# A change to a kernel

A Trainium2 kernel in raw Bass. Each change is traced through the code before it is run; then its result is given, and at the end why.

## The inputs

The reference program's inputs, by name, type and shape:

~~~text
r_dense_x: float32 [2048, 128]
ids: int32 [2048, 26]
tbl_0: float32 [1250, 128]
tbl_1: float32 [125000, 128]
tbl_2: float32 [1000, 128]
tbl_3: float32 [1000, 128]
tbl_4: float32 [12500, 128]
tbl_5: float32 [1250, 128]
tbl_6: float32 [12500, 128]
tbl_7: float32 [12500, 128]
tbl_8: float32 [1250, 128]
tbl_9: float32 [1250, 128]
tbl_10: float32 [12500, 128]
tbl_11: float32 [12500, 128]
tbl_12: float32 [1250, 128]
tbl_13: float32 [12500, 128]
tbl_14: float32 [1000, 128]
tbl_15: float32 [1000, 128]
tbl_16: float32 [12500, 128]
tbl_17: float32 [1000, 128]
tbl_18: float32 [12500, 128]
tbl_19: float32 [1250, 128]
tbl_20: float32 [1250, 128]
tbl_21: float32 [1250, 128]
tbl_22: float32 [1000, 128]
tbl_23: float32 [1000, 128]
tbl_24: float32 [1250, 128]
tbl_25: float32 [1000, 128]
W_top1: float32 [479, 512]
b_top1: float32 [512]
W_top2: float32 [512, 256]
b_top2: float32 [256]
W_top3: float32 [256, 1]
~~~

## The kernel

This version passes the check below. Parts that the changes do not touch are left out, as marked.

~~~python
from contextlib import ExitStack
import numpy as np
import concourse.bass as bass
from concourse import mybir
F32 = mybir.dt.float32
F32R = mybir.dt.float32r
I32 = mybir.dt.int32
ALU = mybir.AluOpType
ACT = mybir.ActivationFunctionType
P = 128
D = 128
TABLES = 26
F = TABLES + 1
HID1, HID2 = 512, 256
HALF = 2 * P
TILES, HALVES = 16, 8
VROWS, SPRAYED = 125, 112
CHUNKS = [8] * 8
KEPT = len(CHUNKS)
CHUNK_AT = [sum(CHUNKS[:n]) for n in range(KEPT + 1)]
UNIT = 2
UNITS = CHUNK_AT[KEPT] // UNIT
HOTS = 10
IDS = 3
PAIRS = (KEPT + 1) // 2
PAIR = [range(2 * p, min(2 * p + 2, KEPT)) for p in range(PAIRS)]
WHOLE_FIRST = 4
SPLIT_AT = {n: i for i, n in enumerate([*range(WHOLE_FIRST, KEPT), *range(WHOLE_FIRST)])}
SIZES = sorted(set(CHUNKS))
ROW_NO_AT = {n: sum(SIZES[:i]) for i, n in enumerate(SIZES)}
GATHERED = TABLES - KEPT
GROUPS = [range(f, min(f + 4, GATHERED)) for f in range(0, GATHERED, 4)]
TURNS = len(GROUPS)
ROWS = GATHERED + 12
FEATS = 2
FPAD = 32
FOUR = 3 * FPAD + F
BATCH = 8
BATCHES = 4
WIDTH = 3
RECTS = [(3, 5), (6, 8), (9, 11), (12, 14), (15, 18), (18, 20), (21, 24), (24, 26), (1, 2)]
RECT_AT = [sum(x[1] for x in RECTS[:n]) for n in range(len(RECTS))]
LAST_BY_SP = 6
ZP_CHUNKS = 4
PACK = 16 * len(RECTS)
OUTS = 7
def feat_turns():
    order = [("ids", 0, n) for n in range(PAIRS)]
    for n in range(PAIRS):
        order += [("pair", 0, n), ("tile", 0, n)]
    order += [("tile", 0, PAIRS), ("ids", 1, 0), ("ids", 1, 1)]
    for t in range(1, TILES):
        h = t // 2
        if t % 2 == 0:
            order += [("tile", t, 0), ("pair", h, 2), ("tile", t, 1), ("ids", h + 1, 0), ("ids", h + 1, 1),
                      ("pair", h, 3), ("tile", t, 2), ("tile", t, 3), ("tile", t, 4)]
        elif h + 1 < HALVES:
            order += [("tile", t, 0), ("tile", t, 1), ("ids", h + 1, 2), ("pair", h + 1, 0), ("tile", t, 2),
                      ("ids", h + 1, 3), ("pair", h + 1, 1), ("tile", t, 3), ("tile", t, 4)]
        else:
            order += [("tile", t, n) for n in range(TURNS)]
    return {x: n for n, x in enumerate(x for x in order if x[0] == "tile" or x[1] < HALVES)}
FEAT_AT = feat_turns()
def units_before(h, n):
    return UNITS * h + CHUNK_AT[n] // UNIT
# ... lines 66 to 70 left out
def bass_dlrm_tower(nc, dense_t, ids_gathered, ids_kept, gathered, kept, w1, b1, w2, b2, w3, out):
    with ExitStack() as ctx:
        def sb(name, shape, dt=F32):
            return ctx.enter_context(nc.sbuf_tensor(name, shape, dt))
        def lo(name, shape):
            at = (nc.sbuf_base + 31) // 32 * 32
            part = ctx.enter_context(nc.sbuf_tensor(name, shape, F32R, align_bytes=32))
            return part, nc.alloc_sbuf_tensor_at(f"{name}_before", shape, F32, offset=at)
        def pb(name, shape):
            return ctx.enter_context(nc.psum_tensor(name, shape, F32))
        def sem(name):
            return ctx.enter_context(nc.semaphore(name))
# ... lines 83 to 85 left out
        table_lo, table = lo("table_lo", [VROWS, CHUNK_AT[KEPT], D])
        ids_now = sb("ids_now", [P, TILES, GATHERED], I32)
        rows = sb("rows", [P, ROWS, D])
        ids_few = sb("ids_few", [PAIRS, 2, HALF], I32)
        ids_few_no = sb("ids_few_no", [P, 2, HALF], F32R)
        ids_all = sb("ids_all", [P, IDS, 2, HALF])
        hot = sb("hot", [P, HOTS, UNIT, HALF], F32R)
        dense = sb("dense", [P, HALF])
        feat = [sb(f"feat{i}", [P, P * FPAD]) for i in range(FEATS)]
        stage = sb("stage", [P, KEPT, P])
        z = sb("z", [P, TABLES, P])
        zp_hi = sb("zp_hi", [P, ZP_CHUNKS, HALF], F32R)
        zp_lo, zp = zip(*[lo(f"zp_lo{i}", [P, ZP_CHUNKS, HALF]) for i in range(2)])
        w1_hi = sb("w1_hi", [P, ZP_CHUNKS, HID1], F32R)
        w1_lo, w1_sb = lo("w1_lo", [P, ZP_CHUNKS, HID1])
        w2_hi = sb("w2_hi", [P, HID1 // P, HID2], F32R)
# ... lines 102 to 105 left out
        hid1_hi = sb("hid1_hi", [P, HID1 // P, HALF], F32R)
        hid1_lo, hid1 = lo("hid1_lo", [P, HID1 // P, HALF])
        hid2 = sb("hid2", [P, HID2 // P, HALF])
        y = sb("y", [1, HALF])
        ps_feat = [pb(f"ps_feat{i}", [P, 512]) for i in range(2)]
        ps_gram = [pb(f"ps_gram{i}", [P, BATCH, P]) for i in range(2)]
        ps_mlp = [pb(f"ps_mlp{i}", [P, 512]) for i in range(2)]
        constants_set = sem("constants_set")
        ident_ready = sem("ident_ready")
        row_no_ready = sem("row_no_ready")
        pads_ready = sem("pads_ready")
        weights_landed = sem("weights_landed")
        biases_landed = sem("biases_landed")
        weights_hi, weights_split = sem("weights_hi"), sem("weights_split")
# ... lines 120 to 123 left out
        ids_few_landed, ids_few_ready = sem("ids_few_landed"), sem("ids_few_ready")
        ids_spread = sem("ids_spread")
# ... lines 126 to 128 left out
        unstaged = sem("unstaged")
        gram_done = sem("gram_done")
        z_by_act, z_by_dve = sem("z_by_act"), sem("z_by_dve")
        packed = [sem(f"packed{i}") for i in range(4)]
        packed_dense = [sem(f"packed_dense{i}") for i in range(2)]
        zp_hi_ready, zp_lo_ready = sem("zp_hi_ready"), sem("zp_lo_ready")
        hid1_hi_ready, hid1_lo_ready = sem("hid1_hi_ready"), sem("hid1_lo_ready")
        mlp_done, mlp_copied = sem("mlp_done"), sem("mlp_copied")
        y_written = sem("y_written")
        block = ctx.enter_context(nc.Block())
        def mlp_bank(at):
            n = at - OUTS * (HALVES - 1)
            return ps_feat[n - 2] if n in (2, 3) else ps_mlp[at % 2]
        def feature(t, first, stop):
            return feat[t % FEATS][:].rearrange("d (c j f) -> d f j c", j=4, f=FPAD)[:, first:stop, :, :]
        def by_group(x):
            return x.rearrange("d f (j c) -> d f j c", j=4)
        def load_table(eng, n):
            x = kept[n].rearrange("(p c) d -> p (c d)", c=CHUNKS[n])
            for rows_of in (slice(0, SPRAYED), slice(SPRAYED, VROWS)):
                eng.dma_start(table[rows_of, CHUNK_AT[n]:CHUNK_AT[n + 1], :].rearrange("p c d -> p (c d)"),
                              x[rows_of, :]).then_inc(table_landed[n], 16)
        def pack_rects(eng, t, rects):
            h, q = t // 2, 32 * (t % 4)
            eng.wait_ge(z_by_act, BATCHES * (t + 1))
            eng.wait_ge(z_by_dve, BATCHES * (t + 1))
            for i in rects:
                (g, height), at = RECTS[i], RECT_AT[i]
                eng.dma_start(zp[h % 2][at:at + height, 0:WIDTH, P * (t % 2):P * (t % 2 + 1)],
                              z[q:q + height, g - 1:g - 1 + WIDTH, :]).then_inc(packed[t % 4], 16)
        @block.sync
        def _(sp):
            def load_ids(h):
                if h > 0:
                    sp.wait_ge(ids_few_ready, h)
                sp.dma_start(ids_few[:], ids_kept[:, h * HALF:(h + 1) * HALF].rearrange("(p k) s -> p k s", k=2)
                             ).then_inc(ids_few_landed, 16)
            def load_dense(h):
                if h > 0:
                    sp.wait_ge(dense_put, 2 * h)
                sp.dma_start(dense[:], dense_t[:, h * HALF:(h + 1) * HALF]).then_inc(dense_landed, 16)
            def pack(t):
                h = t // 2
                if t % 2 == 0:
                    if h >= 2:
                        sp.wait_ge(mlp_done, OUTS * (h - 2) + HID1 // P)
                    sp.dma_start(zp[h % 2][:, ZP_CHUNKS - 1, :], dense_t[:, h * HALF:(h + 1) * HALF]
                                 ).then_inc(packed_dense[h % 2], 16)
                pack_rects(sp, t, range(len(RECTS)) if t < TILES - 1 else range(LAST_BY_SP))
            load_ids(0)
            for n in range(KEPT):
                load_table(sp, n)
            load_dense(0)
            load_ids(1)
            sp.dma_start(w1_sb[:], w1).then_inc(weights_landed, 16)
            sp.dma_start(w2_sb[:], w2.rearrange("(k p) m -> p k m", p=P)).then_inc(weights_landed, 16)
            sp.dma_start(w3_sb[:], w3).then_inc(biases_landed, 16)
            sp.dma_start(b1_sb[:], b1).then_inc(biases_landed, 16)
            sp.dma_start(b2_sb[:], b2).then_inc(biases_landed, 16)
            load_dense(1)
            for t in range(2, TILES + 2):
                h = t // 2
                more = h + 1 < HALVES
                if t % 2 == 0 and more:
                    load_ids(h + 1)
                pack(t - 2)
                if t % 2 == 1 and more:
                    load_dense(h + 1)
        @block.gpsimd
        def _(pool):
            for n in SIZES:
                nc.gpsimd.iota(row_int[:, ROW_NO_AT[n]:ROW_NO_AT[n] + n], [[1, n]], base=0, channel_multiplier=n
                               ).then_inc(row_no_ready, 1)
            pool.wait_ge(constants_set, 1)
            nc.gpsimd.affine_select(out=ident[:], in_=ident[:], compare_op=ALU.not_equal, fill=1.0, base=0,
                                    pattern=[[-1, P]], channel_multiplier=1).then_inc(ident_ready, 1)
            pool.wait_ge(ids_landed, 16)
            for t in range(TILES):
                for n, group in enumerate(GROUPS):
                    if turns_before(t, group.stop - 1) > 0:
                        pool.wait_ge(turned, turns_before(t, group.stop - 1))
                    for f in group:
                        nc.gpsimd.indirect_dma_start(
                            rows[:, row_at(t, f), :], None, gathered[f],
                            bass.IndirectOffsetOnAxis(ap=ids_now[:, t, f:f + 1], axis=0),
                        ).then_inc(rows_landed[t % 2][n], 16)
        @block.tensor
        def _(pe):
# ... lines 217 to 226 left out
            def spread_ids(h, p):
# ... lines 228 to 233 left out
                nc.tensor.matmul(ps_feat[at % 2][:], ident_r[:, p:p + 1].broadcast_to([P, P]),
                                 ids_few_no[:].rearrange("p k s -> p (k s)"), start=True, stop=True).then_inc(ids_spread, 1)
            def look_up(h, p):
                if h >= HALVES:
# ... lines 238 to 240 left out
                for k, n in enumerate(PAIR[p]):
                    result = ps_feat[at % 2][:, k * HALF:(k + 1) * HALF]
                    whole = h == 0 and n < WHOLE_FIRST
                    if whole:
                        pe.wait_ge(table_landed[n], 16 * 2)
                    elif h <= 1:
                        pe.wait_ge(lo_ready, SPLIT_AT[n] + 1)
                    for i in range(CHUNKS[n] // UNIT):
                        u = units_before(h, n) + i
                        pe.wait_ge(hot_built, u + 1)
                        for c in range(UNIT):
                            ch = UNIT * i + c
# ... lines 253 to 257 left out
                            else:
                                nc.tensor.matmul(result, table_hi[:, CHUNK_AT[n] + ch, :], columns,
                                                 start=first, stop=False)
                                mm = nc.tensor.matmul(result, table_lo[:, CHUNK_AT[n] + ch, :], columns,
                                                      start=False, stop=last)
                        mm.then_inc(hot_free, 1)
            def products(t, b):
                x = feat[t % FEATS]
                if b == 0:
                    pe.wait_ge(emptied, max(FEAT_AT["tile", t, TURNS - 1], FEAT_AT["pair", t // 2, PAIRS - 1]) + 1)
                    pe.wait_ge(dense_put, t + 1)
                    if t % 2 == 1:
                        pe.wait_ge(unstaged, t // 2 + 1)
                    if t < FEATS:
                        pe.wait_ge(pads_ready, FEATS)
                at = BATCHES * t + b
                if at >= 2:
                    pe.wait_ge(z_by_act, at - 1)
                    pe.wait_ge(z_by_dve, at - 1)
                for c in range(BATCH):
                    four = x[:, P * (BATCH * b + c):P * (BATCH * b + c + 1)]
                    mm = nc.tensor.matmul(ps_gram[at % 2][0:FOUR, c, 0:4 * F], four[:, 0:FOUR],
                                          four.rearrange("d (j f) -> d j f", f=FPAD)[:, :, 0:F], start=True, stop=True)
                mm.then_inc(gram_done, 1)
            def split_matmuls(at, w_hi, w_lo, x_hi, x_lo, n):
                if at >= 2:
                    pe.wait_ge(mlp_copied, at - 1)
                for c in range(ZP_CHUNKS):
                    for k, (w, x) in enumerate([(w_hi, x_hi), (w_hi, x_lo), (w_lo, x_hi)]):
                        mm = nc.tensor.matmul(ps_mlp[at % 2][:, 0:HALF], w[:, c, n * P:(n + 1) * P], x[:, c, :],
                                              start=(c == 0 and k == 0), stop=(c == ZP_CHUNKS - 1 and k == 2))
                mm.then_inc(mlp_done, 1)
            def three(at, w_hi, w_lo, x_hi, x_lo, n, c, first, last):
                for k, (w, x) in enumerate([(w_hi, x_hi), (w_hi, x_lo), (w_lo, x_hi)]):
                    mm = nc.tensor.matmul(mlp_bank(at)[:, 0:HALF], w[:, c, n * P:(n + 1) * P], x[:, c, :],
                                          start=(first and k == 0), stop=(last and k == 2))
                return mm
            def last_layer1():
                h = HALVES - 1
                at = OUTS * h
                for n in range(HID1 // P):
                    if n < 2:
                        pe.wait_ge(mlp_copied, at + n - 1)
                    elif n == 2:
                        pe.wait_ge(emptied, len(FEAT_AT))
                    if n == 0:
                        pe.wait_ge(zp_lo_ready, h + 1)
                    three(at + n, w1_hi, w1_lo, zp_hi, zp_lo[h % 2], n, ZP_CHUNKS - 1, True, False)
                pe.wait_ge(zp_lo_ready, h + 3)
                for n in range(HID1 // P):
                    for c in range(ZP_CHUNKS - 1):
                        mm = three(at + n, w1_hi, w1_lo, zp_hi, zp_lo[h % 2], n, c, False, c == ZP_CHUNKS - 2)
                    mm.then_inc(mlp_done, 1)
            def last_layer2():
                h = HALVES - 1
                at = OUTS * h + HID1 // P
                for c in range(HID1 // P):
                    pe.wait_ge(hid1_lo_ready, HID1 // P * h + c + 1)
                    if c == 0:
                        pe.wait_ge(mlp_copied, OUTS * h + 2)
                    for n in range(HID2 // P):
                        mm = three(at + n, w2_hi, w2_lo, hid1_hi, hid1_lo, n, c, c == 0, c == HID1 // P - 1)
                        if c == HID1 // P - 1:
                            mm.then_inc(mlp_done, 1)
            def layer1(h, n):
                if h < 0:
                    return
                if n == 0:
                    pe.wait_ge(zp_lo_ready, h + 1)
                    if h == 0:
                        pe.wait_ge(weights_split, 2)
# ... lines 329 to 335 left out
            def layer3(h):
                if h < 0:
                    return
                if h == 0:
                    pe.wait_ge(biases_landed, 16 * 3)
                at = OUTS * h + OUTS - 1
                pe.wait_ge(mlp_copied, at)
                for c in range(HID2 // P):
                    mm = nc.tensor.matmul(mlp_bank(at)[0:1, 0:HALF], w3_sb[:, c:c + 1], hid2[:, c, :],
                                          start=(c == 0), stop=(c == HID2 // P - 1))
                mm.then_inc(mlp_done, 1)
            def even(t):
                h = t // 2
                products(t - 1, 0)
                turn(t, 0)
                products(t - 1, 1)
                look_up(h, 2)
                turn(t, 1)
                products(t - 1, 2)
                spread_ids(h + 1, 0)
                products(t - 1, 3)
                spread_ids(h + 1, 1)
                look_up(h, 3)
                turn(t, 2)
                layer2(h - 3, 0)
                turn(t, 3)
                turn(t, 4)
                layer2(h - 3, 1)
            def odd(t):
                h = t // 2
                products(t - 1, 0)
                turn(t, 0)
                products(t - 1, 1)
                layer3(h - 3)
                turn(t, 1)
                products(t - 1, 2)
                spread_ids(h + 1, 2)
                products(t - 1, 3)
                look_up(h + 1, 0)
                turn(t, 2)
                layer1(h - 2, 0)
                spread_ids(h + 1, 3)
                layer1(h - 2, 1)
                look_up(h + 1, 1)
                turn(t, 3)
                layer1(h - 2, 2)
                turn(t, 4)
                layer1(h - 2, 3)
            def last_odd(t):
                h = t // 2
                products(t - 1, 0)
                turn(t, 0)
                products(t - 1, 1)
                layer3(h - 3)
                turn(t, 1)
                layer1(h - 2, 0)
                products(t - 1, 2)
                layer1(h - 2, 1)
                layer1(h - 2, 2)
                turn(t, 2)
                layer1(h - 2, 3)
                products(t - 1, 3)
                layer2(h - 2, 0)
                layer2(h - 2, 1)
                turn(t, 3)
                layer3(h - 2)
                layer1(h - 1, 0)
                layer1(h - 1, 1)
                turn(t, 4)
                layer1(h - 1, 2)
            pe.wait_ge(ident_ready, 2)
            for p in range(PAIRS):
                spread_ids(0, p)
# ... lines 409 to 427 left out
            last_layer1()
            last_layer2()
            layer3(h + 1)
        def copy_products(eng, copy, js, done, t, b):
            at = BATCHES * t + b
            eng.wait_ge(gram_done, at + 1)
            if t >= 4 and b == 0:
                eng.wait_ge(packed[t % 4], PACK * (t // 4))
            q = 32 * (t % 4)
            for j in js:
                op = copy(z[q:q + F, :, 32 * j + BATCH * b:32 * j + BATCH * (b + 1)],
                          ps_gram[at % 2][32 * j:32 * j + F, :, F * j + 1:F * (j + 1)].rearrange("p c g -> p g c"))
            op.then_inc(done, 1)
        @block.scalar
        def _(act):
            copy = nc.scalar.copy
            def empty_turn(t, n):
                at = FEAT_AT["tile", t, n]
                act.wait_ge(turned, TURNS * t + n + 1)
                if t >= FEATS and n == 0:
                    act.wait_ge(gram_done, BATCHES * (t - FEATS + 1))
                group = GROUPS[n]
                copy(feature(t, group.start, group.stop),
                     by_group(ps_feat[at % 2][:, 0:P * len(group)].rearrange("d (f s) -> d f s", s=P))
                     ).then_inc(emptied, 1)
            def empty_pair(h, p):
                if h >= HALVES:
                    return
                at = FEAT_AT["pair", h, p]
                first, stop = PAIR[p].start, PAIR[p].stop
                act.wait_ge(hot_free, units_before(h, stop))
                found = ps_feat[at % 2][:, 0:HALF * len(PAIR[p])].rearrange("d (f s) -> d f s", s=HALF)
                if p == 0 and h >= 1:
                    act.wait_ge(gram_done, BATCHES * (2 * h - 1))
                copy(feature(2 * h, GATHERED + first, GATHERED + stop), by_group(found[:, :, 0:P]))
                if p == 0 and h >= 1:
                    act.wait_ge(unstaged, h)
                copy(stage[:, first:stop, :], found[:, :, P:HALF]).then_inc(emptied, 1)
            def number_ids(h):
                if h >= HALVES:
                    return
                if h == 0:
                    act.wait_ge(constants_set, 2)
                act.wait_ge(ids_few_landed, 16 * (h + 1))
                if h > 0:
                    act.wait_ge(ids_spread, PAIRS * h)
                copy(ids_few_no[0:PAIRS, :, :], ids_few[:]).then_inc(ids_few_ready, 1)
            def empty_ids(h, p):
                if h >= HALVES:
                    return
                at, no = FEAT_AT["ids", h, p], PAIRS * h + p
                act.wait_ge(ids_spread, no + 1)
                if no >= IDS:
                    old = no - IDS
                    act.wait_ge(hot_built, units_before(old // PAIRS, PAIR[old % PAIRS].stop))
                copy(ids_all[:, no % IDS, :, :].rearrange("p k s -> p (k s)"), ps_feat[at % 2][:]).then_inc(emptied, 1)
            def unstage(t):
                act.wait_ge(emptied, FEAT_AT["pair", t // 2, PAIRS - 1] + 1)
                if t >= FEATS:
                    act.wait_ge(gram_done, BATCHES * (t - FEATS + 1))
                copy(feature(t, GATHERED, TABLES), by_group(stage[:])).then_inc(unstaged, 1)
            def take(t, b):
                copy_products(act, copy, (2, 3), z_by_act, t, b)
            def zp_packed(t):
                act.wait_ge(packed[t % 4], PACK * (t // 4 + 1))
            def split_zp(h, chunks=slice(0, ZP_CHUNKS), samples=slice(0, HALF)):
                copy(zp_hi[:, chunks, samples], zp[h % 2][:, chunks, samples]).then_inc(zp_hi_ready, 1)
            def split_half(h):
                if h < 0:
                    return
                if h >= 1:
                    act.wait_ge(mlp_done, OUTS * (h - 1) + HID1 // P)
                zp_packed(2 * h)
                zp_packed(2 * h + 1)
                act.wait_ge(packed_dense[h % 2], 16 * (h // 2 + 1))
                split_zp(h)
            def result1(h, n):
                if h < 0:
                    return
                at = OUTS * h + n
                if n == 0 and h == 0:
                    act.wait_ge(biases_landed, 16 * 3)
                act.wait_ge(mlp_done, at + 1)
                nc.scalar.activation(hid1[:, n, :], mlp_bank(at)[:, 0:HALF], ACT.Relu,
                                     bias=b1_sb[:, n:n + 1]).then_inc(mlp_copied, 1)
                act.wait_ge(mlp_copied, at + 1)
                copy(hid1_hi[:, n, :], hid1[:, n, :]).then_inc(hid1_hi_ready, 1)
            def result2(h, n):
                if h < 0:
                    return
                at = OUTS * h + HID1 // P + n
                act.wait_ge(mlp_done, at + 1)
                nc.scalar.activation(hid2[:, n, :], mlp_bank(at)[:, 0:HALF], ACT.Relu,
                                     bias=b2_sb[:, n:n + 1]).then_inc(mlp_copied, 1)
            def store_y(h):
                if h < 0:
                    return
                at = OUTS * h + OUTS - 1
                act.wait_ge(mlp_done, at + 1)
                if h > 0:
                    act.wait_ge(y_written, 16 * h)
                copy(y[:], mlp_bank(at)[0:1, 0:HALF]).then_inc(mlp_copied, 1)
                act.wait_ge(mlp_copied, at + 1)
                act.dma_start(out[h * HALF:(h + 1) * HALF, :].rearrange("b o -> o b"), y[:]).then_inc(y_written, 16)
            def even(t):
                h = t // 2
                take(t - 1, 0)
                empty_turn(t, 0)
                take(t - 1, 1)
                number_ids(h + 1)
                empty_pair(h, 2)
                empty_turn(t, 1)
                take(t - 1, 2)
                empty_ids(h + 1, 0)
                take(t - 1, 3)
                empty_ids(h + 1, 1)
                split_half(h - 2)
                empty_pair(h, 3)
                empty_turn(t, 2)
                result2(h - 3, 0)
                empty_turn(t, 3)
                empty_turn(t, 4)
                result2(h - 3, 1)
            def odd(t):
                h = t // 2
                take(t - 1, 0)
                empty_turn(t, 0)
                take(t - 1, 1)
                store_y(h - 3)
                empty_turn(t, 1)
                take(t - 1, 2)
                empty_ids(h + 1, 2)
                take(t - 1, 3)
                unstage(t)
                empty_pair(h + 1, 0)
                empty_turn(t, 2)
                result1(h - 2, 0)
                empty_ids(h + 1, 3)
                result1(h - 2, 1)
                empty_pair(h + 1, 1)
                empty_turn(t, 3)
                result1(h - 2, 2)
                empty_turn(t, 4)
                result1(h - 2, 3)
            def last_odd(t):
                h = t // 2
                take(t - 1, 0)
                empty_turn(t, 0)
                take(t - 1, 1)
                store_y(h - 3)
                empty_turn(t, 1)
                unstage(t)
                result1(h - 2, 0)
                take(t - 1, 2)
                result1(h - 2, 1)
                result1(h - 2, 2)
                empty_turn(t, 2)
                result1(h - 2, 3)
                split_half(h - 1)
                take(t - 1, 3)
                result2(h - 2, 0)
                result2(h - 2, 1)
                empty_turn(t, 3)
                store_y(h - 2)
                result1(h - 1, 0)
                result1(h - 1, 1)
                empty_turn(t, 4)
                result1(h - 1, 2)
            def split_table(n):
                act.wait_ge(table_landed[n], 16 * 2)
                chunks = slice(CHUNK_AT[n], CHUNK_AT[n + 1])
                copy(table_hi[:, chunks, :], table[:, chunks, :]).then_inc(hi_ready, 1)
            act.dma_start(ids_now[:].rearrange("p t f -> p (t f)"), ids_gathered).then_inc(ids_landed, 16)
            number_ids(0)
# ... lines 602 to 622 left out
            for t in range(2, TILES - 2, 2):
                even(t)
                if t == 2:
                    act.wait_ge(weights_landed, 16 * 2)
                    copy(w1_hi[:], w1_sb[:]).then_inc(weights_hi, 1)
                    copy(w2_hi[:], w2_sb[:]).then_inc(weights_hi, 1)
                odd(t + 1)
            even(TILES - 2)
            last_odd(TILES - 1)
            h = HALVES - 2
            for b in range(BATCHES):
                take(TILES - 1, b)
            pack_rects(act, TILES - 1, range(LAST_BY_SP, len(RECTS)))
            result1(h, 3)
            result2(h, 0)
            result2(h, 1)
            act.wait_ge(packed_dense[(h + 1) % 2], 16 * ((h + 1) // 2 + 1))
            split_zp(h + 1, slice(ZP_CHUNKS - 1, ZP_CHUNKS))
            zp_packed(TILES - 2)
            split_zp(h + 1, slice(0, ZP_CHUNKS - 1), slice(0, P))
            store_y(h)
            zp_packed(TILES - 1)
            split_zp(h + 1, slice(0, ZP_CHUNKS - 1), slice(P, HALF))
            for n in range(HID1 // P):
                result1(h + 1, n)
            result2(h + 1, 0)
            result2(h + 1, 1)
            store_y(h + 1)
            act.wait_ge(y_written, 16 * HALVES)
        @block.vector
        def _(dve):
            copy = nc.vector.tensor_copy
            def rest(lo, x, hi):
                return nc.vector.tensor_tensor(lo, x, hi.bitcast(F32), ALU.subtract)
            def build(h, p):
                if h >= HALVES:
                    return
                dve.wait_ge(emptied, FEAT_AT["ids", h, p] + 1)
                ids = ids_all[:, (PAIRS * h + p) % IDS, :, :]
                for k, n in enumerate(PAIR[p]):
                    no = ROW_NO_AT[CHUNKS[n]]
                    for i in range(CHUNKS[n] // UNIT):
                        u = units_before(h, n) + i
                        if u >= HOTS:
                            dve.wait_ge(hot_free, u - HOTS + 1)
                        for c in range(UNIT):
                            op = nc.vector.tensor_scalar(hot[0:VROWS, u % HOTS, c, :], ids[0:VROWS, k, :],
                                                         row_no[0:VROWS, no + UNIT * i + c:no + UNIT * i + c + 1], None,
                                                         ALU.is_equal)
                        op.then_inc(hot_built, 1)
            def put_dense(t):
                dve.wait_ge(dense_landed, 16 * (t // 2 + 1))
                if t >= FEATS:
                    dve.wait_ge(gram_done, BATCHES * (t - FEATS + 1))
                copy(feature(t, TABLES, F)[:, 0, :, :],
                     dense[:, P * (t % 2):P * (t % 2 + 1)].rearrange("d (j c) -> d j c", j=4)).then_inc(dense_put, 1)
            def take(t, b):
                copy_products(dve, copy, (0, 1), z_by_dve, t, b)
            def rest_zp(h, part=0, chunks=slice(0, ZP_CHUNKS), samples=slice(0, HALF)):
                if h < 0:
                    return
                dve.wait_ge(zp_hi_ready, h + part + 1)
                rest(zp_lo[h % 2][:, chunks, samples], zp[h % 2][:, chunks, samples], zp_hi[:, chunks, samples]
                     ).then_inc(zp_lo_ready, 1)
            def rest_hid1(h, n):
                if h < 0:
                    return
                dve.wait_ge(hid1_hi_ready, HID1 // P * h + n + 1)
                rest(hid1_lo[:, n, :], hid1[:, n, :], hid1_hi[:, n, :]).then_inc(hid1_lo_ready, 1)
            def even(t):
                h = t // 2
                take(t - 1, 0)
                rest_hid1(h - 3, 3)
                take(t - 1, 1)
                build(h, 3)
                take(t - 1, 2)
                take(t - 1, 3)
                put_dense(t)
                build(h + 1, 0)
                rest_zp(h - 2)
            def odd(t):
                h = t // 2
                for b in range(BATCHES):
                    take(t - 1, b)
                put_dense(t)
                build(h + 1, 1)
                rest_hid1(h - 2, 0)
                rest_hid1(h - 2, 1)
                build(h + 1, 2)
                rest_hid1(h - 2, 2)
            def last_odd(t):
                h = t // 2
                take(t - 1, 0)
                take(t - 1, 1)
                put_dense(t)
                rest_hid1(h - 2, 0)
                take(t - 1, 2)
                for n in range(1, HID1 // P):
                    rest_hid1(h - 2, n)
                take(t - 1, 3)
                rest_zp(h - 1)
                for n in range(3):
                    rest_hid1(h - 1, n)
            def split_table(n):
                dve.wait_ge(hi_ready, SPLIT_AT[n] + 1)
                if n < WHOLE_FIRST:
                    dve.wait_ge(hot_free, units_before(0, n + 1))
                chunks = slice(CHUNK_AT[n], CHUNK_AT[n + 1])
                rest(table_lo[:, chunks, :], table[:, chunks, :], table_hi[:, chunks, :]).then_inc(lo_ready, 1)
            nc.vector.memset(ident[:], 0.0).then_inc(constants_set, 1)
            nc.vector.memset(ids_few_no[:].bitcast(F32), 0.0).then_inc(constants_set, 1)
            for i in range(FEATS):
                nc.vector.memset(feat[i][:].rearrange("d (s f) -> d s f", f=FPAD)[:, :, F:FPAD], 0.0
                                 ).then_inc(pads_ready, 1)
            dve.wait_ge(row_no_ready, len(SIZES))
            copy(row_no[:], row_int[:]).then_inc(row_no_ready, 1)
            dve.wait_ge(ident_ready, 1)
            copy(ident_r[:], ident[:, 0:PAIRS]).then_inc(ident_ready, 1)
            dve.wait_ge(row_no_ready, len(SIZES) + 1)
            build(0, 0)
            build(0, 1)
# ... lines 744 to 749 left out
            split_table(1)
            take(0, 0)
            split_table(2)
            take(0, 1)
            build(1, 0)
            split_table(3)
            take(0, 2)
            take(0, 3)
            put_dense(1)
            build(1, 1)
            build(1, 2)
            for t in range(2, TILES - 2, 2):
                even(t)
                if t == 2:
                    dve.wait_ge(weights_hi, 2)
                    rest(w1_lo[:], w1_sb[:], w1_hi[:]).then_inc(weights_split, 1)
                    rest(w2_lo[:], w2_sb[:], w2_hi[:]).then_inc(weights_split, 1)
                odd(t + 1)
            even(TILES - 2)
            last_odd(TILES - 1)
            h = HALVES - 2
            for b in range(BATCHES):
                take(TILES - 1, b)
            rest_hid1(h, 3)
            rest_zp(h + 1, 0, slice(ZP_CHUNKS - 1, ZP_CHUNKS))
            rest_zp(h + 1, 1, slice(0, ZP_CHUNKS - 1), slice(0, P))
            rest_zp(h + 1, 2, slice(0, ZP_CHUNKS - 1), slice(P, HALF))
            for n in range(HID1 // P):
                rest_hid1(h + 1, n)
def lay_out_w1(w1, order):
    w = np.zeros((P, ZP_CHUNKS, w1.shape[1]), w1.dtype)
    i, j = np.triu_indices(F, k=1)
    row = np.full((F, F), -1)
    row[i, j] = row[j, i] = np.arange(len(i))
    done = set()
    for (first, height), at in zip(RECTS, RECT_AT):
        for c in range(WIDTH):
            g = first + c
            if g in done:
                continue
            done.add(g)
            n = min(g, height)
            w[at:at + n, c] = w1[row[order[:n], order[g]]]
    w[:, ZP_CHUNKS - 1] = w1[len(i):]
    return w
def kernel(**inputs):
# ... lines 796 to 814 left out
    aps = {k: nc.dram_tensor(k, a.shape, mybir.dt.from_np(a.dtype), kind="ExternalInput").ap()
           for k, a in arrays.items()}
    out = nc.dram_tensor("out_y", (x["ids"].shape[0], 1), F32, kind="ExternalOutput").ap()
# ... lines 818 to 823 left out
~~~

## The check

Each version is built for the chip and then run in the instruction-level simulator with its race detector on. The run must end, and the outputs must be finite and agree with the reference within bounds. A version can fail by a data race, a semaphore race, a deadlock, NaN or inf, wrong values, a read of memory that it has not written, or a refusal by the build. The simulator fills memory that was never written with NaN and refuses most reads of bytes that still belong to an earlier tile. The race detector takes semaphore waits and drains, with what follows from them, as order. Queue order serves between TensorE's matmuls and transposes, except in the row-tile case below; on another engine it does not order a compute instruction's write after an earlier compute instruction's read, whatever the distance. It also counts as data races, when nothing orders them, two engines on one PSUM bank and 32-partition quadrant, reads included; two matmuls from different row tiles of one tiling mode into one bank and quadrant; and two Pool instructions in which different Q7 cores both read or both write the same 16 partitions, the cores being counted from each operand's start partition. A wait on an engine's compute instruction covers its earlier compute instructions. Most reads of SBUF or PSUM bytes last written under another tensor's name are refused, padding included.

## Change 1, to the kernel above

~~~diff
--- before.py
+++ after.py
@@ -33,16 +33,20 @@
 TURNS = len(GROUPS)
 ROWS = GATHERED + 12
 FEATS = 2
-FPAD = 32
-FOUR = 3 * FPAD + F
+FOUR = 4 * F
 BATCH = 8
 BATCHES = 4
+GROUPED = P // 4
+FROM_ROW = (0, 0, 0, 64)
+PLACE = (0, 1, 2, 0)
+PLACES = 3
 WIDTH = 3
 RECTS = [(3, 5), (6, 8), (9, 11), (12, 14), (15, 18), (18, 20), (21, 24), (24, 26), (1, 2)]
 RECT_AT = [sum(x[1] for x in RECTS[:n]) for n in range(len(RECTS))]
-LAST_BY_SP = 6
 ZP_CHUNKS = 4
-PACK = 16 * len(RECTS)
+PACK = 16 * 4 * len(RECTS)
+PACKS = [(i, j) for i in range(len(RECTS)) for j in range(4)]
+LAST_BY_SP, LAST_BY_ACT = PACKS[:16], PACKS[16:]
 OUTS = 7
 def feat_turns():
     order = [("ids", 0, n) for n in range(PAIRS)]
@@ -86,16 +90,17 @@
         table_lo, table = lo("table_lo", [VROWS, CHUNK_AT[KEPT], D])
         ids_now = sb("ids_now", [P, TILES, GATHERED], I32)
         rows = sb("rows", [P, ROWS, D])
-        ids_few = sb("ids_few", [PAIRS, 2, HALF], I32)
-        ids_few_no = sb("ids_few_no", [P, 2, HALF], F32R)
+        at = (nc.sbuf_base + 31) // 32 * 32
+        ids_few_no = ctx.enter_context(nc.sbuf_tensor("ids_few_no", [P, 2, HALF], F32R, align_bytes=32))
+        ids_few = nc.alloc_sbuf_tensor_at("ids_few", [PAIRS, 2, HALF], I32, offset=at)
         ids_all = sb("ids_all", [P, IDS, 2, HALF])
         hot = sb("hot", [P, HOTS, UNIT, HALF], F32R)
         dense = sb("dense", [P, HALF])
-        feat = [sb(f"feat{i}", [P, P * FPAD]) for i in range(FEATS)]
+        feat = [sb(f"feat{i}", [P, P * F]) for i in range(FEATS)]
         stage = sb("stage", [P, KEPT, P])
-        z = sb("z", [P, TABLES, P])
-        zp_hi = sb("zp_hi", [P, ZP_CHUNKS, HALF], F32R)
-        zp_lo, zp = zip(*[lo(f"zp_lo{i}", [P, ZP_CHUNKS, HALF]) for i in range(2)])
+        z = sb("z", [P, 2 * PLACES, TABLES, GROUPED])
+        zp_hi = sb("zp_hi", [P, 8, ZP_CHUNKS, GROUPED], F32R)
+        zp_lo, zp = zip(*[lo(f"zp_lo{i}", [P, 8, ZP_CHUNKS, GROUPED]) for i in range(2)])
         w1_hi = sb("w1_hi", [P, ZP_CHUNKS, HID1], F32R)
         w1_lo, w1_sb = lo("w1_lo", [P, ZP_CHUNKS, HID1])
         w2_hi = sb("w2_hi", [P, HID1 // P, HID2], F32R)
@@ -106,14 +111,13 @@
         hid1_hi = sb("hid1_hi", [P, HID1 // P, HALF], F32R)
         hid1_lo, hid1 = lo("hid1_lo", [P, HID1 // P, HALF])
         hid2 = sb("hid2", [P, HID2 // P, HALF])
-        y = sb("y", [1, HALF])
+        y = hid2[0:1, 0, :]
         ps_feat = [pb(f"ps_feat{i}", [P, 512]) for i in range(2)]
         ps_gram = [pb(f"ps_gram{i}", [P, BATCH, P]) for i in range(2)]
         ps_mlp = [pb(f"ps_mlp{i}", [P, 512]) for i in range(2)]
         constants_set = sem("constants_set")
         ident_ready = sem("ident_ready")
         row_no_ready = sem("row_no_ready")
-        pads_ready = sem("pads_ready")
         weights_landed = sem("weights_landed")
         biases_landed = sem("biases_landed")
         weights_hi, weights_split = sem("weights_hi"), sem("weights_split")
@@ -129,7 +133,7 @@
         unstaged = sem("unstaged")
         gram_done = sem("gram_done")
         z_by_act, z_by_dve = sem("z_by_act"), sem("z_by_dve")
-        packed = [sem(f"packed{i}") for i in range(4)]
+        packed = [sem(f"packed{i}") for i in range(2)]
         packed_dense = [sem(f"packed_dense{i}") for i in range(2)]
         zp_hi_ready, zp_lo_ready = sem("zp_hi_ready"), sem("zp_lo_ready")
         hid1_hi_ready, hid1_lo_ready = sem("hid1_hi_ready"), sem("hid1_lo_ready")
@@ -140,7 +144,7 @@
             n = at - OUTS * (HALVES - 1)
             return ps_feat[n - 2] if n in (2, 3) else ps_mlp[at % 2]
         def feature(t, first, stop):
-            return feat[t % FEATS][:].rearrange("d (c j f) -> d f j c", j=4, f=FPAD)[:, first:stop, :, :]
+            return feat[t % FEATS][:].rearrange("d (c j f) -> d f j c", j=4, f=F)[:, first:stop, :, :]
         def by_group(x):
             return x.rearrange("d f (j c) -> d f j c", j=4)
         def load_table(eng, n):
@@ -149,18 +153,21 @@
                 eng.dma_start(table[rows_of, CHUNK_AT[n]:CHUNK_AT[n + 1], :].rearrange("p c d -> p (c d)"),
                               x[rows_of, :]).then_inc(table_landed[n], 16)
         def pack_rects(eng, t, rects):
-            h, q = t // 2, 32 * (t % 4)
-            eng.wait_ge(z_by_act, BATCHES * (t + 1))
-            eng.wait_ge(z_by_dve, BATCHES * (t + 1))
-            for i in rects:
+            h = t // 2
+            eng.wait_ge(z_by_dve, BATCHES // 2 * (t + 1) + (t == TILES - 1))
+            eng.wait_ge(z_by_act, BATCHES // 2 * (t + 1))
+            for i, j in rects:
                 (g, height), at = RECTS[i], RECT_AT[i]
-                eng.dma_start(zp[h % 2][at:at + height, 0:WIDTH, P * (t % 2):P * (t % 2 + 1)],
-                              z[q:q + height, g - 1:g - 1 + WIDTH, :]).then_inc(packed[t % 4], 16)
+                eng.dma_start(zp[h % 2][at:at + height, 4 * (t % 2) + j, 0:WIDTH, :],
+                              z[F * j:F * j + height, PLACES * (t % 2) + PLACE[j], g - 1:g - 1 + WIDTH, :]
+                              ).then_inc(packed[t % 2], 16)
         @block.sync
         def _(sp):
             def load_ids(h):
                 if h > 0:
-                    sp.wait_ge(ids_few_ready, h)
+                    sp.wait_ge(ids_spread, PAIRS * h)
+                else:
+                    sp.wait_ge(constants_set, 2)
                 sp.dma_start(ids_few[:], ids_kept[:, h * HALF:(h + 1) * HALF].rearrange("(p k) s -> p k s", k=2)
                              ).then_inc(ids_few_landed, 16)
             def load_dense(h):
@@ -172,9 +179,9 @@
                 if t % 2 == 0:
                     if h >= 2:
                         sp.wait_ge(mlp_done, OUTS * (h - 2) + HID1 // P)
-                    sp.dma_start(zp[h % 2][:, ZP_CHUNKS - 1, :], dense_t[:, h * HALF:(h + 1) * HALF]
-                                 ).then_inc(packed_dense[h % 2], 16)
-                pack_rects(sp, t, range(len(RECTS)) if t < TILES - 1 else range(LAST_BY_SP))
+                    sp.dma_start(zp[h % 2][:, :, ZP_CHUNKS - 1, :], dense_t[:, h * HALF:(h + 1) * HALF].rearrange(
+                        "d (j c) -> d j c", c=GROUPED)).then_inc(packed_dense[h % 2], 16)
+                pack_rects(sp, t, PACKS if t < TILES - 1 else LAST_BY_SP)
             load_ids(0)
             for n in range(KEPT):
                 load_table(sp, n)
@@ -268,28 +275,26 @@
                     pe.wait_ge(dense_put, t + 1)
                     if t % 2 == 1:
                         pe.wait_ge(unstaged, t // 2 + 1)
-                    if t < FEATS:
-                        pe.wait_ge(pads_ready, FEATS)
                 at = BATCHES * t + b
                 if at >= 2:
-                    pe.wait_ge(z_by_act, at - 1)
-                    pe.wait_ge(z_by_dve, at - 1)
+                    pe.wait_ge([z_by_dve, z_by_act][at % 2], at // 2)
                 for c in range(BATCH):
-                    four = x[:, P * (BATCH * b + c):P * (BATCH * b + c + 1)]
-                    mm = nc.tensor.matmul(ps_gram[at % 2][0:FOUR, c, 0:4 * F], four[:, 0:FOUR],
-                                          four.rearrange("d (j f) -> d j f", f=FPAD)[:, :, 0:F], start=True, stop=True)
+                    four = x[:, FOUR * (BATCH * b + c):FOUR * (BATCH * b + c + 1)]
+                    mm = nc.tensor.matmul(ps_gram[at % 2][0:FOUR, c, 0:FOUR], four, four, start=True, stop=True)
                 mm.then_inc(gram_done, 1)
+            def chunk(x, c):
+                return x[:, :, c, :] if len(x.shape) == 4 else x[:, c, :]
             def split_matmuls(at, w_hi, w_lo, x_hi, x_lo, n):
                 if at >= 2:
                     pe.wait_ge(mlp_copied, at - 1)
                 for c in range(ZP_CHUNKS):
                     for k, (w, x) in enumerate([(w_hi, x_hi), (w_hi, x_lo), (w_lo, x_hi)]):
-                        mm = nc.tensor.matmul(ps_mlp[at % 2][:, 0:HALF], w[:, c, n * P:(n + 1) * P], x[:, c, :],
+                        mm = nc.tensor.matmul(ps_mlp[at % 2][:, 0:HALF], w[:, c, n * P:(n + 1) * P], chunk(x, c),
                                               start=(c == 0 and k == 0), stop=(c == ZP_CHUNKS - 1 and k == 2))
                 mm.then_inc(mlp_done, 1)
             def three(at, w_hi, w_lo, x_hi, x_lo, n, c, first, last):
                 for k, (w, x) in enumerate([(w_hi, x_hi), (w_hi, x_lo), (w_lo, x_hi)]):
-                    mm = nc.tensor.matmul(mlp_bank(at)[:, 0:HALF], w[:, c, n * P:(n + 1) * P], x[:, c, :],
+                    mm = nc.tensor.matmul(mlp_bank(at)[:, 0:HALF], w[:, c, n * P:(n + 1) * P], chunk(x, c),
                                           start=(first and k == 0), stop=(last and k == 2))
                 return mm
             def last_layer1():
@@ -428,15 +433,16 @@
             last_layer1()
             last_layer2()
             layer3(h + 1)
-        def copy_products(eng, copy, js, done, t, b):
+        def copy_products(eng, copy, done, t, b, groups=range(BATCH)):
             at = BATCHES * t + b
             eng.wait_ge(gram_done, at + 1)
-            if t >= 4 and b == 0:
-                eng.wait_ge(packed[t % 4], PACK * (t // 4))
-            q = 32 * (t % 4)
-            for j in js:
-                op = copy(z[q:q + F, :, 32 * j + BATCH * b:32 * j + BATCH * (b + 1)],
-                          ps_gram[at % 2][32 * j:32 * j + F, :, F * j + 1:F * (j + 1)].rearrange("p c g -> p g c"))
+            if t >= 2 and b < 2:
+                eng.wait_ge(packed[t % 2], PACK * (t // 2))
+            first, stop = groups[0], groups[-1] + 1
+            for j in range(4):
+                rows_of = slice(FROM_ROW[j], F * (j + 1))
+                op = copy(z[rows_of, PLACES * (t % 2) + PLACE[j], :, BATCH * b + first:BATCH * b + stop],
+                          ps_gram[at % 2][rows_of, first:stop, F * j + 1:F * (j + 1)].rearrange("p c g -> p g c"))
             op.then_inc(done, 1)
         @block.scalar
         def _(act):
@@ -466,11 +472,7 @@
             def number_ids(h):
                 if h >= HALVES:
                     return
-                if h == 0:
-                    act.wait_ge(constants_set, 2)
                 act.wait_ge(ids_few_landed, 16 * (h + 1))
-                if h > 0:
-                    act.wait_ge(ids_spread, PAIRS * h)
                 copy(ids_few_no[0:PAIRS, :, :], ids_few[:]).then_inc(ids_few_ready, 1)
             def empty_ids(h, p):
                 if h >= HALVES:
@@ -486,12 +488,12 @@
                 if t >= FEATS:
                     act.wait_ge(gram_done, BATCHES * (t - FEATS + 1))
                 copy(feature(t, GATHERED, TABLES), by_group(stage[:])).then_inc(unstaged, 1)
-            def take(t, b):
-                copy_products(act, copy, (2, 3), z_by_act, t, b)
+            def take(t, b, groups=range(BATCH)):
+                copy_products(act, copy, z_by_act, t, b, groups)
             def zp_packed(t):
-                act.wait_ge(packed[t % 4], PACK * (t // 4 + 1))
-            def split_zp(h, chunks=slice(0, ZP_CHUNKS), samples=slice(0, HALF)):
-                copy(zp_hi[:, chunks, samples], zp[h % 2][:, chunks, samples]).then_inc(zp_hi_ready, 1)
+                act.wait_ge(packed[t % 2], PACK * (t // 2 + 1))
+            def split_zp(h, chunks=slice(0, ZP_CHUNKS), js=slice(0, 8)):
+                copy(zp_hi[:, js, chunks, :], zp[h % 2][:, js, chunks, :]).then_inc(zp_hi_ready, 1)
             def split_half(h):
                 if h < 0:
                     return
@@ -517,6 +519,8 @@
                     return
                 at = OUTS * h + HID1 // P + n
                 act.wait_ge(mlp_done, at + 1)
+                if n == 0 and h > 0:
+                    act.wait_ge(y_written, 16 * h)
                 nc.scalar.activation(hid2[:, n, :], mlp_bank(at)[:, 0:HALF], ACT.Relu,
                                      bias=b2_sb[:, n:n + 1]).then_inc(mlp_copied, 1)
             def store_y(h):
@@ -524,20 +528,16 @@
                     return
                 at = OUTS * h + OUTS - 1
                 act.wait_ge(mlp_done, at + 1)
-                if h > 0:
-                    act.wait_ge(y_written, 16 * h)
-                copy(y[:], mlp_bank(at)[0:1, 0:HALF]).then_inc(mlp_copied, 1)
+                copy(y, mlp_bank(at)[0:1, 0:HALF]).then_inc(mlp_copied, 1)
                 act.wait_ge(mlp_copied, at + 1)
-                act.dma_start(out[h * HALF:(h + 1) * HALF, :].rearrange("b o -> o b"), y[:]).then_inc(y_written, 16)
+                act.dma_start(out[h * HALF:(h + 1) * HALF, :].rearrange("b o -> o b"), y).then_inc(y_written, 16)
             def even(t):
                 h = t // 2
-                take(t - 1, 0)
                 empty_turn(t, 0)
                 take(t - 1, 1)
                 number_ids(h + 1)
                 empty_pair(h, 2)
                 empty_turn(t, 1)
-                take(t - 1, 2)
                 empty_ids(h + 1, 0)
                 take(t - 1, 3)
                 empty_ids(h + 1, 1)
@@ -550,12 +550,10 @@
                 result2(h - 3, 1)
             def odd(t):
                 h = t // 2
-                take(t - 1, 0)
                 empty_turn(t, 0)
                 take(t - 1, 1)
                 store_y(h - 3)
                 empty_turn(t, 1)
-                take(t - 1, 2)
                 empty_ids(h + 1, 2)
                 take(t - 1, 3)
                 unstage(t)
@@ -571,14 +569,12 @@
                 result1(h - 2, 3)
             def last_odd(t):
                 h = t // 2
-                take(t - 1, 0)
                 empty_turn(t, 0)
                 take(t - 1, 1)
                 store_y(h - 3)
                 empty_turn(t, 1)
                 unstage(t)
                 result1(h - 2, 0)
-                take(t - 1, 2)
                 result1(h - 2, 1)
                 result1(h - 2, 2)
                 empty_turn(t, 2)
@@ -630,19 +626,19 @@
             even(TILES - 2)
             last_odd(TILES - 1)
             h = HALVES - 2
-            for b in range(BATCHES):
-                take(TILES - 1, b)
-            pack_rects(act, TILES - 1, range(LAST_BY_SP, len(RECTS)))
+            take(TILES - 1, 1)
+            take(TILES - 1, 3, range(BATCH // 2))
+            pack_rects(act, TILES - 1, LAST_BY_ACT)
             result1(h, 3)
             result2(h, 0)
             result2(h, 1)
             act.wait_ge(packed_dense[(h + 1) % 2], 16 * ((h + 1) // 2 + 1))
             split_zp(h + 1, slice(ZP_CHUNKS - 1, ZP_CHUNKS))
             zp_packed(TILES - 2)
-            split_zp(h + 1, slice(0, ZP_CHUNKS - 1), slice(0, P))
+            split_zp(h + 1, slice(0, ZP_CHUNKS - 1), slice(0, 4))
             store_y(h)
             zp_packed(TILES - 1)
-            split_zp(h + 1, slice(0, ZP_CHUNKS - 1), slice(P, HALF))
+            split_zp(h + 1, slice(0, ZP_CHUNKS - 1), slice(4, 8))
             for n in range(HID1 // P):
                 result1(h + 1, n)
             result2(h + 1, 0)
@@ -676,13 +672,13 @@
                     dve.wait_ge(gram_done, BATCHES * (t - FEATS + 1))
                 copy(feature(t, TABLES, F)[:, 0, :, :],
                      dense[:, P * (t % 2):P * (t % 2 + 1)].rearrange("d (j c) -> d j c", j=4)).then_inc(dense_put, 1)
-            def take(t, b):
-                copy_products(dve, copy, (0, 1), z_by_dve, t, b)
-            def rest_zp(h, part=0, chunks=slice(0, ZP_CHUNKS), samples=slice(0, HALF)):
+            def take(t, b, groups=range(BATCH)):
+                copy_products(dve, copy, z_by_dve, t, b, groups)
+            def rest_zp(h, part=0, chunks=slice(0, ZP_CHUNKS), js=slice(0, 8)):
                 if h < 0:
                     return
                 dve.wait_ge(zp_hi_ready, h + part + 1)
-                rest(zp_lo[h % 2][:, chunks, samples], zp[h % 2][:, chunks, samples], zp_hi[:, chunks, samples]
+                rest(zp_lo[h % 2][:, js, chunks, :], zp[h % 2][:, js, chunks, :], zp_hi[:, js, chunks, :]
                      ).then_inc(zp_lo_ready, 1)
             def rest_hid1(h, n):
                 if h < 0:
@@ -693,17 +689,15 @@
                 h = t // 2
                 take(t - 1, 0)
                 rest_hid1(h - 3, 3)
-                take(t - 1, 1)
                 build(h, 3)
                 take(t - 1, 2)
-                take(t - 1, 3)
                 put_dense(t)
                 build(h + 1, 0)
                 rest_zp(h - 2)
             def odd(t):
                 h = t // 2
-                for b in range(BATCHES):
-                    take(t - 1, b)
+                take(t - 1, 0)
+                take(t - 1, 2)
                 put_dense(t)
                 build(h + 1, 1)
                 rest_hid1(h - 2, 0)
@@ -713,13 +707,11 @@
             def last_odd(t):
                 h = t // 2
                 take(t - 1, 0)
-                take(t - 1, 1)
                 put_dense(t)
                 rest_hid1(h - 2, 0)
                 take(t - 1, 2)
                 for n in range(1, HID1 // P):
                     rest_hid1(h - 2, n)
-                take(t - 1, 3)
                 rest_zp(h - 1)
                 for n in range(3):
                     rest_hid1(h - 1, n)
@@ -731,9 +723,6 @@
                 rest(table_lo[:, chunks, :], table[:, chunks, :], table_hi[:, chunks, :]).then_inc(lo_ready, 1)
             nc.vector.memset(ident[:], 0.0).then_inc(constants_set, 1)
             nc.vector.memset(ids_few_no[:].bitcast(F32), 0.0).then_inc(constants_set, 1)
-            for i in range(FEATS):
-                nc.vector.memset(feat[i][:].rearrange("d (s f) -> d s f", f=FPAD)[:, :, F:FPAD], 0.0
-                                 ).then_inc(pads_ready, 1)
             dve.wait_ge(row_no_ready, len(SIZES))
             copy(row_no[:], row_int[:]).then_inc(row_no_ready, 1)
             dve.wait_ge(ident_ready, 1)
@@ -750,11 +739,9 @@
             split_table(1)
             take(0, 0)
             split_table(2)
-            take(0, 1)
             build(1, 0)
             split_table(3)
             take(0, 2)
-            take(0, 3)
             put_dense(1)
             build(1, 1)
             build(1, 2)
@@ -768,12 +755,13 @@
             even(TILES - 2)
             last_odd(TILES - 1)
             h = HALVES - 2
-            for b in range(BATCHES):
-                take(TILES - 1, b)
+            take(TILES - 1, 0)
+            take(TILES - 1, 2)
+            take(TILES - 1, 3, range(BATCH // 2, BATCH))
             rest_hid1(h, 3)
             rest_zp(h + 1, 0, slice(ZP_CHUNKS - 1, ZP_CHUNKS))
-            rest_zp(h + 1, 1, slice(0, ZP_CHUNKS - 1), slice(0, P))
-            rest_zp(h + 1, 2, slice(0, ZP_CHUNKS - 1), slice(P, HALF))
+            rest_zp(h + 1, 1, slice(0, ZP_CHUNKS - 1), slice(0, 4))
+            rest_zp(h + 1, 2, slice(0, ZP_CHUNKS - 1), slice(4, 8))
             for n in range(HID1 // P):
                 rest_hid1(h + 1, n)
 def lay_out_w1(w1, order):
~~~

### Trace

1. Hunks in order.
- Constants: `FPAD` goes and `FOUR` becomes 108. `FROM_ROW`, `PLACE` and `PLACES` are new. `PACK` goes from 144 to 576. `PACKS` has 36 entries, split 16/20 for the last tile.
- SBUF: `ids_few` lies over `ids_few_no`; `feat` is 128*27; `z` is [P,6,26,32]; `zp*` is [P,8,4,32]; `y` is `hid2[0:1,0,:]`.
- Semaphores: `pads_ready` goes; `packed` has 2 entries.
- SP: `pack_rects`, `load_ids` and the dense DMA.
- PE: `products` waits on one z semaphore; `chunk` is added.
- `copy_products`: four copies per batch, one engine per batch.
- ACT: `number_ids`, `take`, `split_zp`, `result2`, `store_y`; takes of b = 0, 2 removed from `even`, `odd`, `last_odd`; tail changed.
- DVE: takes of b = 1, 3 removed from the loops and from the start-up; pad memsets removed; tail changed.

2. Space per partition. `z` goes from 13312 to 19968 bytes, +6656. The two `feat` save 2*2560 = 5120, `ids_few` saves 2048 and `y` saves 1024. The net is -1536 before alignment, so space closes.

3. Is the gram layout right? `feature` puts group-local sample c, group j, feature f at 108c+27j+f, and `four` takes 108 contiguous values. Block j is rows 27j.. and columns 27j... The 26+1 features fill all 27 slots, so no pad is read. Output per c starts at 512c bytes, and four c values fill a 2 KiB bank.

4. Are the copies' starts and places legal? j=0 copies rows 0:27 to place 0; j=1 rows 0:54 to place 1; j=2 rows 0:81 to place 2; j=3 rows 64:108 to place 0. Starts are 0 or 64, and the place 0 ranges are disjoint. Packing reads rows 27j to 27j+26 at most, all inside what was copied; for j=3 the top is 107. Columns end at g-1+3 = 26 for g=24. Heights sum to 5+8+11+14+18+20+24+26+2 = 128, so every `zp` row is written. Sample 128*(t%2)+32j+c is block 4*(t%2)+j, which `chunk` reads in the right order.

5. Is `ids_few` over `ids_few_no` safe? The memset fills `ids_few_no` (constants_set 2), and SP waits for 2 before the first DMA. The DMA writes `ids_few` on four partitions, and `copy(ids_few_no[0:PAIRS, :, :], ids_few[:])` reads that name and rewrites the bytes elementwise. The next load has `sp.wait_ge(ids_spread, PAIRS * h)`, so PE's reads are over. For h=1 the threshold is 4 and for h=2 it is 8; SP reaches the latter before pack(0), and tile 2's takes, the first to need pack(0), come later in odd(3). No cycle shows.

6. Is `y` in `hid2` safe? `store_y(h)` waits for layer3's mlp_done, after PE read `hid2`. result2(h,0) has `act.wait_ge(y_written, 16 * h)`. store_y(h-1) is always issued first: in odd(t) before the next even, in last_odd store_y(4) before result2(5,0) and store_y(5) after result2(5,1), and at the tail store_y(6) before result2(7,0). This closes.

7. Does depth two for `z` deadlock? Tile 2 waits packed[0] >= 576, from pack(0). Tile 14 waits 4032, from tiles 0 to 12; pack(12) needs mlp_done 28+4 = 32, from layer1(4,3) in odd(13). Tile 15 waits packed[1] >= 4032, through pack(13). Each producer is earlier. Tile t+2's increments need tile t's full count first, so a threshold cannot be met by mixed tiles. The Trainium skill does not say how large a semaphore value may be; 4608 is the new top.

8. Tail: batch 63 is shared. ACT copies c 0:4 (first bank of `ps_gram[1]`) and DVE c 4:8 (second bank). By the printed takes, tiles 1 to 15 give ACT 2 each, 30 in all, and DVE 2 each plus 1, 31. DVE's tile 0 gives 2, so 33 matches `BATCHES // 2 * (t + 1) + (t == TILES - 1)`. ACT needs 32, so its tile 0 must give exactly 2.

9. How often does ACT take tile 0? Its start-up lies in lines 602 to 622, left out. The count can be formed from the passing version. There `pack_rects` at t=15 waits `z_by_act >= 64`. Printed takes cover tile 1 in even(2), up to tile 13 in even(14), tile 14 in last_odd and tile 15 at the tail: 15*4 = 60. Only `copy_products` with `z_by_act` increments that semaphore. The left-out start-up therefore issues four takes of tile 0, b = 0 to 3.

10. Does the diff edit them? The hunk `-571,14 +569,12` ends with offset -4, and the next is `-630,19 +626,19`, also -4. No hunk lies between, so lines 602 to 622 are unchanged. ACT still takes b = 0, 1, 2, 3 of tile 0, while DVE's start-up was edited to `take(0, 0)` and `take(0, 2)`.

11. Trace of tile 0. With the new `copy_products`, either engine's take copies all four blocks. After gram_done = 1, ACT take(0,0) and DVE take(0,0) both wait only for that value. Both read `ps_gram[0]` partitions 0:108 and both write `z[rows, 0..2, :, 0:8]`. Nothing printed orders the two. The PSUM page of the Trainium skill counts a ScalarE read against a VectorE read on one bank and quadrant as a collision; the check counts it too, and the shared `z` writes are a second race.

12. PE's guard also breaks. products(0,2) has at=2 and waits only `z_by_dve >= 1`, so it may overwrite `ps_gram[0]` while ACT's batch 0 copy reads it. products(0,3) waits `z_by_act >= 1`, which ACT's take(0,0) already supplies, before take(0,1) has emptied `ps_gram[1]`. From there `z_by_act` runs two ahead: 4 after tile 0 where pack(0) asks for 2. pack(1) asks for 4, met before ACT copied tile 1 at all, so its DMAs can read `z` beside ACT's writes.

13. Can this end as a hang? The surplus only loosens `>=` waits, so no wait becomes unreachable by it. A read of unwritten `z` in pack(1) is possible on some schedules, but the tile 0 conflict comes earlier and is unordered on every schedule.

14. Weighing. The layout, overlays, y reuse, pack depth and split tail close. The fault is ACT's tile 0 takes, left at four by the unchanged start-up while DVE takes b = 0 and 2 too. It rests on the count 64 - 60 = 4 and the equal hunk offsets, not on a printed line. The forecast is a data race at batch 0 of tile 0, in `ps_gram[0]` and `z`, ahead of the early packing of tile 1.

Verdict before the run: it fails with a data race (chance of passing: 23 in 100).

### Result

The version passed the check.

## Why change 1 passed

A near version was refused by the build:

~~~text
AssertionError: TensorCopy input 0 (ps_gram0) accesses 49 partitions starting at partition 32; an SBUF/PSUM operand of a non-DMA instruction must start at partition 0 (up to 128 partitions), 64 (up to 64) or 32 or 96 (up to 32)
  line 626, in _: odd(1)
  line 557, in odd: take(t - 1, 0)
  line 494, in take: copy_products(act, copy, (2, 3), z_by_act, t, b)
  line 442, in copy_products: op = copy(z[rows_of, 2 * (t % 2) + j, :, BATCH * b:BATCH * (b + 1)],
~~~

From that version to this one (the hunks that bear on the fault; 16 others are left out):

~~~diff
--- before.py
+++ after.py
@@ -38,12 +38,14 @@
 BATCHES = 4
 GROUPED = P // 4
-FROM_ROW = (0, 0, 32, 64)
-Z_PLACES = 6
+FROM_ROW = (0, 0, 0, 64)
+PLACE = (0, 1, 2, 0)
+PLACES = 3
 WIDTH = 3
 RECTS = [(3, 5), (6, 8), (9, 11), (12, 14), (15, 18), (18, 20), (21, 24), (24, 26), (1, 2)]
 RECT_AT = [sum(x[1] for x in RECTS[:n]) for n in range(len(RECTS))]
-LAST_BY_SP = 6
 ZP_CHUNKS = 4
-PACK = 16 * len(RECTS)
+PACK = 16 * 4 * len(RECTS)
+PACKS = [(i, j) for i in range(len(RECTS)) for j in range(4)]
+LAST_BY_SP, LAST_BY_ACT = PACKS[:16], PACKS[16:]
 OUTS = 7
 def feat_turns():
@@ -96,5 +99,5 @@
         feat = [sb(f"feat{i}", [P, P * F]) for i in range(FEATS)]
         stage = sb("stage", [P, KEPT, P])
-        z = sb("z", [P, Z_PLACES, TABLES, GROUPED])
+        z = sb("z", [P, 2 * PLACES, TABLES, GROUPED])
         zp_hi = sb("zp_hi", [P, 8, ZP_CHUNKS, GROUPED], F32R)
         zp_lo, zp = zip(*[lo(f"zp_lo{i}", [P, 8, ZP_CHUNKS, GROUPED]) for i in range(2)])
@@ -150,15 +153,12 @@
                 eng.dma_start(table[rows_of, CHUNK_AT[n]:CHUNK_AT[n + 1], :].rearrange("p c d -> p (c d)"),
                               x[rows_of, :]).then_inc(table_landed[n], 16)
-        def by_sample(x, step):
-            return bass.AP(tensor=x.tensor, offset=x.offset, ap=[list(x.ap[0]), [step, 4], [1, WIDTH * GROUPED]])
         def pack_rects(eng, t, rects):
             h = t // 2
-            eng.wait_ge(z_by_act, BATCHES * (t + 1))
-            eng.wait_ge(z_by_dve, BATCHES * (t + 1))
-            for i in rects:
+            eng.wait_ge(z_by_dve, BATCHES // 2 * (t + 1) + (t == TILES - 1))
+            eng.wait_ge(z_by_act, BATCHES // 2 * (t + 1))
+            for i, j in rects:
                 (g, height), at = RECTS[i], RECT_AT[i]
-                to = zp[h % 2][at:at + height, 4 * (t % 2), 0:WIDTH, :]
-                come = z[0:height, 2 * (t % 2), g - 1:g - 1 + WIDTH, :]
-                eng.dma_start(by_sample(to, ZP_CHUNKS * GROUPED), by_sample(come, F * come.ap[0][0] + TABLES * GROUPED)
+                eng.dma_start(zp[h % 2][at:at + height, 4 * (t % 2) + j, 0:WIDTH, :],
+                              z[F * j:F * j + height, PLACES * (t % 2) + PLACE[j], g - 1:g - 1 + WIDTH, :]
                               ).then_inc(packed[t % 2], 16)
         @block.sync
@@ -276,6 +278,5 @@
                 at = BATCHES * t + b
                 if at >= 2:
-                    pe.wait_ge(z_by_act, at - 1)
-                    pe.wait_ge(z_by_dve, at - 1)
+                    pe.wait_ge([z_by_dve, z_by_act][at % 2], at // 2)
                 for c in range(BATCH):
                     four = x[:, FOUR * (BATCH * b + c):FOUR * (BATCH * b + c + 1)]
@@ -433,13 +434,14 @@
             last_layer2()
             layer3(h + 1)
-        def copy_products(eng, copy, js, done, t, b):
+        def copy_products(eng, copy, done, t, b, groups=range(BATCH)):
             at = BATCHES * t + b
             eng.wait_ge(gram_done, at + 1)
-            if t >= 2 and b == 0:
+            if t >= 2 and b < 2:
                 eng.wait_ge(packed[t % 2], PACK * (t // 2))
-            for j in js:
+            first, stop = groups[0], groups[-1] + 1
+            for j in range(4):
                 rows_of = slice(FROM_ROW[j], F * (j + 1))
-                op = copy(z[rows_of, 2 * (t % 2) + j, :, BATCH * b:BATCH * (b + 1)],
-                          ps_gram[at % 2][rows_of, :, F * j + 1:F * (j + 1)].rearrange("p c g -> p g c"))
+                op = copy(z[rows_of, PLACES * (t % 2) + PLACE[j], :, BATCH * b + first:BATCH * b + stop],
+                          ps_gram[at % 2][rows_of, first:stop, F * j + 1:F * (j + 1)].rearrange("p c g -> p g c"))
             op.then_inc(done, 1)
         @block.scalar
@@ -491,6 +489,6 @@
                     act.wait_ge(gram_done, BATCHES * (t - FEATS + 1))
                 copy(feature(t, GATHERED, TABLES), by_group(stage[:])).then_inc(unstaged, 1)
-            def take(t, b):
-                copy_products(act, copy, (2, 3), z_by_act, t, b)
+            def take(t, b, groups=range(BATCH)):
+                copy_products(act, copy, z_by_act, t, b, groups)
             def zp_packed(t):
                 act.wait_ge(packed[t % 2], PACK * (t // 2 + 1))
@@ -542,5 +539,4 @@
                 empty_pair(h, 2)
                 empty_turn(t, 1)
-                take(t - 1, 2)
                 empty_ids(h + 1, 0)
                 take(t - 1, 3)
@@ -718,5 +708,4 @@
                 h = t // 2
                 take(t - 1, 0)
-                take(t - 1, 1)
                 put_dense(t)
                 rest_hid1(h - 2, 0)
~~~

The easiest place to break was the start partition of the product copies. The message states the rule: a non-DMA SBUF/PSUM operand starts at partition 0 (up to 128), 64 (up to 64), or 32 or 96 (up to 32). The near version had `FROM_ROW = (0, 0, 32, 64)`, so j=2 took rows 32:81, which is 49 partitions from 32, and the build refused it.

Here `FROM_ROW = (0, 0, 0, 64)` gives 0:27, 0:54, 0:81 and 64:108; the last is 44 partitions from 64. The wider copies also bring rows of other groups, so `PLACE = (0, 1, 2, 0)` gives j=0, 1 and 2 a place each. Group 3 shares place 0 with 0:27, which it does not touch. Packing reads `z[F * j:F * j + height, PLACES * (t % 2) + PLACE[j], ...]`, always inside its own group's rows.

The traceback also shows how ACT takes tile 0: `odd(1)`, then `take(t - 1, 0)`. In this version `odd` keeps only b=1 and b=3. DVE's start-up has `take(0, 0)` and `take(0, 2)`. Even batches thus belong to DVE and odd ones to ACT, except that batch 63 is shared, as `pe.wait_ge([z_by_dve, z_by_act][at % 2], at // 2)` requires. The totals are 32 for ACT and 33 for DVE, which meet the last `pack_rects` waits.

On a chip. No chip run of this version is shown, and a pass in the simulator leaves that open.

The trace in hindsight. Step 10 went wrong. Its offsets are right and the start-up is unedited, but it concluded that "ACT still takes b = 0, 1, 2, 3 of tile 0". That assumed the four calls of step 9 were written out there, not made by calling `odd(1)`, whose body the change edits.

The printed code pointed to `odd(1)`: `products` needs `unstaged >= 1` for tile 1, the printed loop first reaches `unstage` at t=3, and `unstage` is called only inside ACT's `odd` and `last_odd`. Its guard `if t >= FEATS` is false, for odd t, only at t=1. So `odd(1)` carried tile 0's takes, now two.

Steps 11 and 12 fall with it: no shared batch 0 and no surplus of two in `z_by_act`. Step 13 and the verdict in step 14 rest on the same error. Step 4 did close the start-partition risk, with the right rows and places, and step 8's requirement that ACT give exactly 2 for tile 0 was met.

To carry over. When a change redistributes work between engines inside helper functions, find which helper the start-up must call, using semaphores that only that helper increments, before counting its takes as unchanged. When copied row ranges are widened to reach a legal start partition, check that each destination keeps the rows later read.
